# A change to a kernel

A Trainium2 kernel in raw Bass. Each change is traced through the code before it is run; then its result is given, and at the end why.

## The inputs

From the reference program:

~~~python
kernel_name = 'mk_gnn_resnorm_d4_gnn_r16_b71bc1'
~~~

The reference program's inputs, by name, type and shape:

~~~text
x: float32 [6250, 128]
src: int32 [106250]
dst: int32 [106250]
L0_gnn_lin_w: float32 [128, 128]
L0_gnn_lin_b: float32 [128]
L0_gnn_weight: float32 [3, 128, 128]
L0_gnn_w_ih: float32 [384, 128]
L0_gnn_w_hh: float32 [384, 128]
L0_gnn_b_ih: float32 [384]
L0_gnn_b_hh: float32 [384]
L1_gnn_hyperedge_weight: float32 [6250]
L1_gnn_W: float32 [128, 128]
L1_gnn_b: float32 [128]
L1_gnn_gamma: float32 [128]
L1_gnn_beta: float32 [128]
L2_gnn_kernel: float32 [128, 128]
L2_gnn_kernel1: float32 [128, 128]
L2_gnn_kernel2: float32 [128, 128]
L2_gnn_gamma: float32 [128]
L2_gnn_beta: float32 [128]
L3_gnn_We1: float32 [256, 128]
L3_gnn_be1: float32 [128]
L3_gnn_We2: float32 [128, 128]
L3_gnn_be2: float32 [128]
L3_gnn_Wn1: float32 [256, 128]
L3_gnn_bn1: float32 [128]
L3_gnn_Wn2: float32 [128, 128]
L3_gnn_bn2: float32 [128]
~~~

## The kernel

This version passes the check below. Parts that the changes do not touch are left out, as marked.

~~~python
import math
from contextlib import ExitStack
import concourse.bass as bass
from concourse import mybir
F32 = mybir.dt.float32
F32R = mybir.dt.float32r
F16 = mybir.dt.float16
BF16 = mybir.dt.bfloat16
I32 = mybir.dt.int32
I16 = mybir.dt.int16
U8 = mybir.dt.uint8
ALU = mybir.AluOpType
ACT = mybir.ActivationFunctionType
AX_X = mybir.AxisListType.X
P = 128
N = 6250
E = 106250
NB = (N + P - 1) // P
NBP = 52
NP = NBP * P
CB = 2
CN = CB * P
NODE_ITERS = NP // (2 * CN)
NC = 2 * NODE_ITERS
EC = 832
E_FULL = E // EC
CH = 8
NEAR_BLOCKS = 30
VB = NEAR_BLOCKS + 2 * NB
NEAR_FROM = NB - NEAR_BLOCKS
WINDOW = 4
T = -(-((E + VB * (P - 1)) // P) // (2 * CH)) * 2 * CH
CHUNKS = T // CH
SLOTS = 3
TP = -(-T // P) * P
KEY_BITS = 15
NEAR_RANKS, MIDDLE_RANKS = 3, 6
W = 132
SC = 16
EDGE_TILES = P * EC // P
PAD_NODE = NB * P
NODE_BITS = 13
TG = -(-T // P)
# ... lines 44 to 51 left out
EXT_BLOCKS = NBP - NB
assert (E - 1) // RUN <= NP - EXT
GROUPS = 13
GW = NP // GROUPS
NEAR_TO, MIDDLE_TO = (NEAR_RANKS - 1) * GW, (MIDDLE_RANKS - 1) * GW
SPOTS = 6
LOOPS = CHUNKS // SPOTS
# ... lines 59 to 65 stand in the diff
TURNS = NBP // KT
TW = KT * GW
ROW = NBP * GW
CELLS = GROUPS * P * ROW
assert CELLS % GW == 0 and CELLS & (1 << 17) - 1 == 0 and P * EC < 1 << 17
RING = 4
SL = 8
SLW = EC // SL
# ... lines 74 to 77 left out
assert HALO % SHIFTS == 0 and TRIES % 4 == 0 and RUN > SLW and SL * SLE == P * EC
# ... lines 79 to 87 left out
assert min(PIECES) > 8
# ... lines 89 to 106 left out
        self.sem, self.base = sem, base
def wait(eng, sem, value):
    if isinstance(value, int) and value <= 0:
        return
    if isinstance(sem, Count):
        eng.wait_ge(sem.sem, value + sem.base)
    else:
        eng.wait_ge(sem, value)
def turns(eng, count, body, peeled=1):
    for i in range(peeled):
        body(i)
    with eng.Fori(peeled, count) as i:
        body(i)
def gnn(nc, d):
    ctx = ExitStack()
    with ctx:
# ... lines 123 to 126 left out
        def dram(name, shape, dt=F32):
            return nc.dram_tensor(name, shape, dt, kind="Internal").ap()
# ... lines 129 to 133 left out
        lower_late, x_fm = sb_as("x_fm", "lower_late", [P, NP])
        acc = sb("acc", [P, NBP * W])
        stage_r, stage = sb_as("stage", "stage_r", [P, NBP * W])
        tiles_r, big = sb_as("big", "tiles_r", [P, 2 * NP])
        gather_idx = sb("gather_idx", [P, TP], I32)
        local = sb("local", [P, TP])
        block_of = sb("block_of", [P, T], I16)
        cell_at = sb("cell_at", [P, EC], I32)
        cell_val = sb("cell_val", [P, EC], F16)
        halves_of = big[:, NP + 14 * CN:NP + 14 * CN + NBP * 6].rearrange("p (b s) -> p b s", s=6)
        rows_r, rows = sb_as("rows", "rows_r", [P, 2 * CH, W])
        onehot = sb("onehot", [P, 2 * CH, P])
        idx_ring = sb("idx_ring", [P, 2 * SC], I32)
        val_ring = sb("val_ring", [P, 2 * SC], I32)
# ... lines 148 to 164 left out
        block_row, row_row = block_of[0:1, :], block_of[32:33, :]
        blank = w_hh.bitcast(BF16)[:, 0:WINDOW * P]
# ... lines 167 to 173 left out
        ext_i = sb("ext_i", [P, 24 + 2 * SL], I32)
        slab_f = sb("slab_f", [P, 6, SL])
        group_f = sb("group_f", [P, 2, GROUPS + 3])
        need = sb("need", [P, GROUPS + 3], I32)
        marks = sb("marks", [1, 4], I32)
# ... lines 179 to 181 left out
        acc_nm = acc[:, :].rearrange("p (b w) -> p b w", w=W)
        stage_nm = stage[:, :].rearrange("p (b w) -> p b w", w=W)
        stage_rows = stage[:, 0:NP].rearrange("p (b f) -> p b f", f=P)
        upper_rows = stage_r[:, 0:NP].rearrange("p (b f) -> p b f", f=P)
# ... lines 186 to 197 left out
        edge_b = [big[:, k * S8:(k + 1) * S8] for k in range(6)]
        packed, dst_s, src_s, int_a = [edge_a[k][:, 0:EC].bitcast(I32) for k in range(4)]
        bins = edge_a[6][:, 0:EC]
        slot_addr = edge_a[7][:, 0:EC].bitcast(I32)
        ee, ones_row, scan, prod, pos0 = [edge_b[k][:, 0:EC] for k in range(5)]
        mask = edge_b[5][:, 0:EC // 4].bitcast(U8)
        KEYS = SLW + HALO
        keyx = stage[:, NBP * W - SL * KEYS:NBP * W].rearrange("p (s c) -> p s c", s=SL)
        spill = big[:, 6 * S8:6 * S8 + HALO]
        assert 6 * S8 + HALO <= NP
        tail = NP + 14 * CN
        EQ_W = SHIFTS * SLW
        eq = [big[:, tail + k * EQ_W // 2:tail + (k + 1) * EQ_W // 2].bitcast(BF16)[:, 0:SHIFTS * SLW]
              .rearrange("p (m c) -> p m c", c=SLW) for k in range(4)]
        assert SHIFTS * SLW <= EQ_W
        h = tail + 4 * (EQ_W // 2)
        count_b, base = big[:, h:h + MASKB], big[:, h + MASKB:h + 2 * MASKB]
        tiny = big[:, h + 2 * MASKB:h + 2 * MASKB + 24]
        tiny_i = big[:, h + 2 * MASKB + 24:h + 2 * MASKB + 32].bitcast(I32)
        assert h + 2 * MASKB + 32 <= 2 * NP and EQ_W % 2 == 0
# ... lines 218 to 222 left out
        ahead = edge_a[3][:, 0:EC]
        place = edge_a[4][:, 0:EC]
        chunk = edge_a[5][:, 0:EC].bitcast(I32)
        col_v = edge_a[6][:, 0:EC].bitcast(I32)
        first = edge_a[7][:, 0:EC]
        extra_n, extra = edge_b[4][:, 0:EC], edge_b[5][:, 0:EC]
        tile_ge = big[:, NP + 6 * CN:NP + 6 * CN + TP]
        later_half = big[:, NP + 6 * CN + TP:NP + 6 * CN + TP + T // 2]
        far_half = big[:, NP + 6 * CN + TP + T // 2:NP + 6 * CN + TP + T]
        blk0_h = big[:, tail:tail + EC // 2].bitcast(F16)
        mask_h = [edge_b[2 + s][:, 0:EC // 2].bitcast(F16) for s in range(2)]
        assert 6 * CN + 2 * TP <= 14 * CN and EC <= TP
        slot_at, slot_val = gather_idx[:, 0:EC], local[:, 0:EC].bitcast(I32)
        hot_low, hot_block = onehot[:, 0:EXT_BLOCKS, :], onehot[:, EXT_BLOCKS:2 * EXT_BLOCKS, 0:NBP]
        pair_idx = sb("pair_idx", [P, TG], I32)
        pair_blk = sb("pair_blk", [P, TG])
        flag = sb("flag", [P, 1], I32)
        real_block = sb("real_block", [P, 1])
        early_need = sb("early_need", [1, ROW_PAIRS], I32)
# ... lines 242 to 246 left out
        assert 16 * P + SL * P + 1 + 4 * P <= NBP * W - SL * KEYS
# ... lines 248 to 251 left out
        assert 4 * len(BACK) <= 2 * CH
        rows_flat = rows[:, :, :].rearrange("p t w -> p (t w)")
        onehot_flat = onehot[:, :, :].rearrange("p t e -> p (t e)")
        zeros_h = rows_flat.bitcast(F16)[:, 0:TW]
        zeros_b = rows_flat.bitcast(BF16)[:, 0:GW]
        tile32 = [big[:, s * TW:(s + 1) * TW] for s in range(3)] + [rows_flat[:, 0:TW]]
        tile_r = [tiles_r[:, s * TW:(s + 1) * TW] for s in range(3)] + [rows_r[:, 0:TW]]
        raw_on = [onehot_flat.bitcast(F16)[:, s * TW:(s + 1) * TW] for s in range(2)]
        raw_big = raw_on + [big[:, tail + s * TW // 2:tail + (s + 1) * TW // 2].bitcast(F16) for s in range(2)]
        att_rows = x_fm[:, TW:TW + KT * P]
        raw_att = raw_on + [x_fm[:, s * TW // 2:(s + 1) * TW // 2].bitcast(F16) for s in range(2)]
        assert 3 * TW <= NP and 2 * CH * W >= TW and tail + TW <= 2 * NP
        ext_cut = big[:, NP:NP + DX]
        flips = [ps[:, 2 * q:2 * q + 2, :].rearrange("p b f -> p (b f)").bitcast(F16)
                 .rearrange("p (j m c) -> p j m c", j=KT, m=KT) for q in range(2)]
        turned = [big[:, at:at + TW // 2].bitcast(F16).rearrange("p (j m c) -> p j m c", j=KT, m=KT)
                  for at in [tail - (3 - s) * TW // 2 for s in range(3)] + [tail + TW]]
        assert tail - 3 * TW // 2 >= NP + DX and tail + 3 * TW // 2 <= 2 * NP and len(turned) == RING
        weight_sums = degree[:, :, :].rearrange("p t k -> p (t k)")[:, 0:GROUPS * NBP]
        weights_at = NP + DX
        weights_of = [big[:, weights_at + k * GW:weights_at + (k + 1) * GW] for k in range(2)]
        weighed_to = [big[:, at:at + GW] for at in [weights_at + k * GW for k in range(2, 2 + RING)] + [tail + TW, tail + TW + GW]]
        assert weights_at + (2 + RING) * GW <= tail and tail + TW + 2 * GW <= 2 * NP
        pairs_at = weights_at + 2 * GW
        pair_rows, pair_f, pair_src = [big[:, at:at + TP].rearrange("p (g e) -> p g e", g=TG)
                                       for at in (pairs_at, pairs_at + TP, tail + TW)]
        pair_h = pair_rows.rearrange("p g e -> p (g e)").bitcast(BF16)[:, 0:TP].rearrange("p (g e) -> p g e", g=TG)
        pair_rows, row_src = pair_rows.bitcast(I32), pair_src.bitcast(I32)
        whole, left = EDGE_ROWS // P, EDGE_ROWS % P
        assert whole + 1 < TG and left == P // 2
        assert pairs_at + 2 * TP <= tail and tail + TW + TP <= 2 * NP
        beside_at = TW + KT * P
        x3_cols = degree[:, :, :].rearrange("p t k -> p (t k)")[:, 0:KT * P]
        p_rows = [cell_at.bitcast(F32)[:, 0:KT * P], big[:, 3 * TW:3 * TW + KT * P]]
        assert TW + KT * P + 4 * CH * P <= NP and KT * P <= EC and 3 * TW + KT * P <= NP
        edges = dram("edges", (P * EC, 1), I32)
        hyper_row = dram("hyper_row", (NP, 1))
        relay_at = dram("relay_at", (RELAID * SLE, 1), I32)
# ... lines 290 to 296 stand in the diff
        table = dram("table", (NP, P))
        local_rows = dram("local_rows", (TP, P), BF16)
        degree_row = dram("degree_row", (NP, 1))
        stage_end = sem("stage_end")
        boundary = {}
        ended = {}
        def end_stage(eng, nc_eng, name=None):
            boundary[eng] = boundary.get(eng, 0) + 1
            if name:
                ended[name] = 4 * boundary[eng]
            nc_eng.drain().then_inc(stage_end, 1)
            eng.wait_ge(stage_end, 4 * boundary[eng])
        tile_landed = [sem(f"tile_landed{s}") for s in range(RING)]
        rows_opened = sem("rows_opened")
        made = {}
        def S(name):
            if name not in made:
# ... lines 314 to 320 stand in the diff
        rows_kept, tables_ready = [Count(S(name), NC * GRU_LAYERS) for name in ("n_ready", "r_ready")]
        turned_stored = [S(f"turned_stored{s}") for s in range(RING)]
        after_first = [Count(S(f"turned_stored{s}"), 16 * -(-(FIRST_TURNS - s) // RING)) for s in range(3)]
        weights_landed, table_stored = after_first[0:2], after_first[2]
        def weights_before(p, s):
            return (p - 1) * ((GROUPS + 1 - s) // 2)
        TURNED = ["_h0x", 0, 1, 2, "_hp", "_hr", "_x2", "_x3"]
# ... lines 328 to 336 left out
        def upper(out, value):
            return nc.vector.tensor_scalar(out.bitcast(I32), value.bitcast(I32), LOW, LOW, ALU.logical_shift_right,
                                           ALU.logical_shift_left)
        def rest(out, value, cut):
            return nc.vector.tensor_tensor(out, value, cut, ALU.subtract)
# ... lines 342 to 345 left out
        LIN_B, B_R, B_Z, B_IN, B_HN, HY_B, HY_G, HY_BE, AT_G, AT_BE, N1_B, SCALE, SHIFT = range(13)
        E2_B, MINUS_ONE, PLACE, EPS_COL = 17, 18, 20, 21
        def col(j):
            return cols[:, j:j + 1]
        ring_ohT = stage[:, 0:2 * CH * P].rearrange("p (t e) -> p t e", e=P)
        ring_e = stage[:, 2 * CH * P:4 * CH * P].rearrange("p (t e) -> p t e", e=P)
        targets_at = NP + (SLOTS + 2) * CH * P
# ... lines 353 to 361 stand in the diff
        hot_ring = [onehot[:, k * CH:(k + 1) * CH, :] for k in range(2)] + \
            [rows_flat[:, 0:CH * P].rearrange("p (t e) -> p t e", e=P)]
        degree_part = cell_at.bitcast(F32)[0:1, 0:GW]
# ... lines 365 to 371 stand in the diff
        iota_bank, node_bank = ps[:, 7, 0:P], ps[:, 4, :]
        block_regs = {}
        def registers(eng, which, table, per, c):
            if (eng, which) not in block_regs:
                block_regs[eng, which] = [eng.alloc_register(f"{which}{u}") for u in range(per)]
# ... lines 377 to 385 stand in the diff
        def groups(w):
            per = 512 // w
            return [(g, range(g * per, min((g + 1) * per, CH))) for g in range(-(-CH // per))]
        def psum_sum(h, u, w):
            per = 512 // w
            return ps[:, h * -(-CH // per) + u // per, (u % per) * w:(u % per + 1) * w]
        def turns_before(p):
# ... lines 393 to 395 left out
        def first_pass(eng, body):
            for n, g in enumerate(FIRST_ORDER):
                body(n, g, FIRST_ORDER[n - 1], TURNS * n, 0)
        def first_pass_ext(eng, body):
            for n, g in enumerate(FIRST_ORDER):
                body(n, g, FIRST_ORDER[n - 1], EXT_FROM + n, 0)
        def matrix(eng, p, body):
            before = turns_before(p)
            body(0, GROUPS - 1, before, 0)
            def groups_of(i):
                for n in range(LOOPED):
                    body(1 + n, LOOPED * i + n, before + TURNS * (1 + n), i)
            turns(eng, (GROUPS - 1) // LOOPED, groups_of)
# ... lines 409 to 415 left out
        def matrix_sp(p, sp):
# ... lines 417 to 422 left out
            def scale_load(s, g):
                sp.wait_ge(S("inverse_stored"), 16)
                sp.dma_start(weights_of[s], hyper_row[bass.ds(g * GW, GW), :].rearrange("c a -> a c")
                             .to_broadcast([P, GW])).then_inc(weights_landed[s].sem, 16)
            def body(n, g, first_turn, i):
                for t in range(TURNS):
# ... lines 429 to 432 left out
                    if t == 0 and p in WEIGHED:
                        sp.dma_start(weights_of[n % 2], hyper_row[bass.ds(g * GW, GW), :].rearrange("c a -> a c")
                                     .to_broadcast([P, GW])).then_inc(weights_landed[n % 2].sem, 16)
# ... lines 436 to 449 left out
        def landed(eng, first_turn, t, i, step=STEP):
            turn = first_turn + t
            eng.wait_ge(tile_landed[turn % RING], 16 * (turn // RING + 1) + 16 * (step // RING) * i)
        ALL, HEAD, REST = (0, KT), (0, 1), (1, KT)
        def first_sp(sp):
            tiles = adj_t[0:CELLS, :].rearrange("(r c) a -> r (c a)", c=ROW)
            def load(turn, g, t, blocks):
                wait(sp, S("cast_act"), turn - RING + 1)
                wait(sp, S("turned"), turn - RING + 1)
                span = slice(blocks[0] * GW, blocks[1] * GW)
                sp.dma_start(raw_tile(0, turn % RING)[:, span], tiles[g * P:(g + 1) * P, t * TW:(t + 1) * TW][:, span]
                             ).then_inc(tile_landed[turn % RING], 16)
            sp.wait_ge(S("need_ready"), 1)
            def group_there(g):
                sp.wait_ge(S("slab_done"), sp.value_load(need[0:1, g:g + 1], min_val=1, max_val=len(UNITS)))
            for n, g in enumerate(FIRST_ORDER):
                group_there(g)
                for t in range(TURNS):
                    load(TURNS * n + t, g, t, ALL if t < TURNS - 1 else HEAD)
            sp.wait_ge(S("at_ext"), 16 * EXT_BLOCKS)
            for n, g in enumerate(FIRST_ORDER):
                load(EXT_FROM + n, g, TURNS - 1, REST)
            group_there(FIRST_LAST)
            for t in range(TURNS):
                load(LAST_FROM + t, FIRST_LAST, t, ALL)
            for s in range(RING):
                sp.wait_ge(turned_stored[s], 16 * -(-(FIRST_TURNS - s) // RING))
        def first_act(act):
# ... lines 478 to 488 left out
            def body(n, g, before, first_turn, i):
                for t in range(TURNS):
# ... lines 491 to 494 left out
                    elif not (n == 0 and isinstance(i, int)):
                        store(first_turn + t - 2, STEP * i, before, TURNS + t - 2, (HEAD if t else ALL))
            def rows_behind(n, g, before, turn, i):
# ... lines 498 to 502 left out
                else:
                    store(turn - 1, LOOPED * i, before, TURNS - 1, REST)
# ... lines 505 to 515 left out
        def first_pe(pe):
# ... lines 517 to 539 left out
            def body(n, g, before, first_turn, i):
                wait(pe, S("group_out"), n - 1 + LOOPED * i)
                tiles_of(n, first_turn, i, NB)
            def rows_behind(n, g, before, turn, i):
# ... lines 544 to 561 left out
        def first_dve(dve):
# ... lines 563 to 576 left out
            def body(n, g, before, first_turn, i):
                for t in range(TURNS):
                    turned_out(first_turn + t, STEP * i, 16 * (STEP // RING) * i, g, t, ALL if t < TURNS - 1 else HEAD)
                    if t == 2 and not (n == 0 and isinstance(i, int)):
                        group_out(n - 1, before, first_turn + STEP * i)
# ... lines 582 to 589 left out
            def rows_behind(n, g, before, turn, i):
                turned_out(turn, LOOPED * i, 16 * (LOOPED // RING) * i, g, TURNS, REST)
                if not (n == 0 and isinstance(i, int)):
                    rows_added(n - 1, before, turn - 1, i)
# ... lines 594 to 749 left out
        def matrix_dve(p, dve):
            mode = MODES[p]
            def group_out(n, g, used, i=0):
# ... lines 753 to 763 left out
                nc.vector.tensor_copy(acc[:, bass.ds(g * KT * W, KT * W)].rearrange("p (a b w) -> p a b w", a=2, w=W)[:, :, :, 0:AW],
# ... lines 765 to 767 left out
            def att_inverse(q, g):
                of = bass.ds(g * KT, KT)
                step.chunk(q)
# ... lines 771 to 787 left out
            def att_normed(q, g):
                dve.wait_ge(S("at_deviation"), q + 1)
                step(nc.vector.reciprocal(small[:, 3, bass.ds(g * KT, KT)], small[:, 2, bass.ds(g * KT, KT)]))
                for b in range(KT):
                    blk = att_rows[:, b * P:(b + 1) * P]
                    last = nc.vector.tensor_scalar(blk, blk, mv_chunk[:, b // CB, b % CB, 0:1],
                                                   small[:, 3, bass.ds(g * KT + b, 1)], ALU.subtract, ALU.mult)
# ... lines 795 to 807 left out
            def pair_locals():
                for b in range(TG):
                    last = nc.vector.tensor_scalar(pair_f[:, b, :], pair_rows[:, b, :], pair_blk[:, b:b + 1], None, ALU.subtract)
# ... lines 811 to 814 left out
            def row_sources():
                for of, g in row_parts:
                    last = nc.vector.tensor_scalar(row_src[of, g, :], row_src[of, g, :], KEY_BITS, None, ALU.logical_shift_right)
                chain(dve)(last)
            def row_limits():
                for of, g in row_parts:
                    last = nc.vector.tensor_scalar(pair_src[of, g, :], row_src[of, g, :], float(N - 1), None, ALU.min)
                last.then_inc(S("pair_values"), 1)
            pair_steps = [pair_keys, pair_locals, pair_halves, row_sources, row_limits]
            def pairs_kept():
                dve.wait_ge(S("pair_flipped"), 1)
                for v, (out, most) in enumerate(((local, TP), (gather_idx, EDGE_ROWS))):
# ... lines 827 to 850 left out
            def body(n, g, first_turn, i):
                for t in range(TURNS):
# ... lines 853 to 878 left out
                    before = GROUPS - 1 if isinstance(i, int) and n == 1 else g - 1
                    if t == (5 if p == SCALED else 2) and n > 0:
                        group_out(n - 1, before, first_turn + STEP * i, i)
                        if mode == "att":
                            att_inverse(n - 1 + LOOPED * i, before)
                    if t == 3 and n > 0 and mode == "att":
                        att_added(n - 1 + LOOPED * i, before)
                    if t == 5 and n > 0 and mode == "att":
                        att_normed(n - 1 + LOOPED * i, before)
# ... lines 888 to 893 left out
        class Spot:
            def __init__(self, i, h, nodes_done=False):
                self.i, self.h = i, h
                self.nodes = not nodes_done and h == SPOTS - 1
                self.nodes_done = nodes_done
                self.u = self.chunk = SPOTS * i + h
                self.known = isinstance(i, int)
                self.par, self.hot, self.slot = h % 2, h % HOTS, h % SLOTS
                self.use = SPOTS // SLOTS * i + h // SLOTS
                self.pair = SPOTS // 2 * i + h // 2
                self.first = self.known and i == 0 and h == 0
                self.last = self.known and i == LOOPS - 1 and h == SPOTS - 1
            def after(self):
                return Spot(self.i, self.h + 1) if self.h + 1 < SPOTS else Spot(self.i + 1, 0)
            def before(self):
                return Spot(self.i, self.h - 1) if self.h else Spot(self.i - 1, SPOTS - 1)
            def q_bank(self, g):
# ... lines 911 to 918 stand in the diff
                    body(Spot(i, h, nodes_done))
            turn(0)
            with eng.Fori(1, GROUPS) as i:
                turn(i)
            with eng.Fori(GROUPS, LOOPS - 1) as i:
                turn(i, True)
            turn(LOOPS - 1, True)
        def rows_pool(pool):
            pool.wait_ge(S("pair_flipped"), 2)
# ... lines 928 to 935 stand in the diff
            for k in range(ROW_PAIRS):
                pool.wait_ge(table_stored.sem, pool.value_load(early_need[0:1, k:k + 1], min_val=table_stored.base + 16 * NEAR_RANKS,
                                                               max_val=table_stored.base + 16 * GROUPS))
                pool.sem_inc(rows_opened, 1)
                if k == BESIDE:
                    wait(pool, table_stored, 16 * GROUPS)
                    pool.wait_ge(S("weight_act"), KT * PASS_TURNS)
                to = pair_ring[k % 2 + 2 * (k >= BESIDE)]
# ... lines 944 to 946 left out
                    if u == CH + CH // 2 and k > 0:
                        stored(k - 1)
                    r = 2 * CH * k + u
                    nc.gpsimd.indirect_dma_start(to[:, u * P:(u + 1) * P], None, table[0:N, :],
                                                 bass.IndirectOffsetOnAxis(gather_idx[:, r:r + 1], 0)).then_inc(rows_in[k % 2].sem, 16)
            store(ROW_PAIRS - 1)
# ... lines 953 to 967 stand in the diff
                sp.dma_start(targets[spot.par], local_rows[bass.ds(CH * spot.chunk, CH), :].rearrange("(a t) e -> a (t e)", a=1)
                             .to_broadcast([P, CH * P])).then_inc(targets_landed[spot.par], 16)
                if spot.h == 1 and not spot.nodes_done:
# ... lines 971 to 985 stand in the diff
                h = spot.par
                out = ring_ohT[:, h * CH:(h + 1) * CH, :].rearrange("p t e -> p (t e)")
                wait(act, targets_landed[h], 16 * (spot.pair + 1))
                wait(act, S("q_given"), 2 * (spot.u - 2) + 2)
                nc.scalar.activation(out, targets[h], ACT.Abs, bias=col(PLACE)).then_inc(S("hot_distance"), 1)
                wait(act, S("hot_distance"), spot.u + 1)
                nc.scalar.activation(out, out, ACT.Relu, bias=ones[:, 0:1], scale=-1.0).then_inc(S("hot_turned"), 1)
            turned_hots(Spot(0, 0))
            def body(spot):
                h = spot.par
                if not spot.last:
                    turned_hots(spot.after())
# ... lines 998 to 1002 left out
                for g in range(2):
                    pre = ring_e[:, h * CH + 4 * g:h * CH + 4 * g + 4, :].rearrange("p t e -> p (t e)")
                    wait(act, S("edge_pre"), 2 * spot.u + g + 1)
                    nc.scalar.activation(pre, pre, ACT.Relu).then_inc(S("edge_act"), 1)
            edge_turns(act, body)
        def edge_pe(pe):
            def sums_of(spot):
                h = spot.par
                registers(pe, "window", window_table, CH // WINDOW, spot.chunk)
                column = tile_columns(pe, h)
                wait(pe, S("hot_ready"), spot.u + 1)
                for g in range(2):
# ... lines 1015 to 1018 left out
                    for u in range(WINDOW * g, WINDOW * (g + 1)):
                        last = nc.tensor.matmul(ps[:, 2 * h + g, bass.ds(column[u] * P, P)], ring_e[:, h * CH + u, :],
                                                hot_ring[spot.hot][:, u, :], start=False, stop=True, skip_group_check=True)
                    last.then_inc(S("summed"), 1)
            def node_half(spot):
                wait(pe, S("edge_pre"), 2 * spot.u)
# ... lines 1025 to 1027 left out
            def body(spot):
                h = spot.par
                registers(pe, f"block{h}", block_table, CH, spot.chunk)
                blk = kept(pe, f"block{h}")
# ... lines 1032 to 1034 left out
                for g in range(2):
                    wait(pe, S("edge_pre"), 2 * spot.u + g - 3 + 1)
                    for u in range(4 * g, 4 * g + 4):
                        last = nc.tensor.matmul(spot.q_bank(g)[:, (u % 4) * P:(u % 4 + 1) * P], ring_ohT[:, h * CH + u, :],
# ... lines 1039 to 1041 left out
                if not spot.first:
                    sums_of(spot.before())
# ... lines 1044 to 1049 left out
        def edge_dve(dve):
            def hots(spot):
                nc.vector.tensor_tensor(
                    hot_ring[spot.hot],
                    iota_bank.unsqueeze(1).to_broadcast([P, CH, P]),
                    local[:, bass.ds(CH * spot.chunk, CH)].unsqueeze(2).to_broadcast([P, CH, P]),
                    ALU.is_equal).then_inc(S("hot_ready"), 1)
            chain(dve)(nc.vector.tensor_copy(iota_bank, iota[:, :]))
            chain(dve)(nc.vector.memset(blank, 0.0))
            hots(Spot(0, 0))
# ... lines 1060 to 1090 stand in the diff
        def flip_pe(tag, pe, src, c, s, ready):
            taken, done = F("flip_taken", tag), F("flip_done", tag)
            wait(pe, ready, c + 1)
            wait(pe, taken, c - 1)
            for b in range(CB):
                last = nc.tensor.transpose(ps[:, 4 + s, b * P:(b + 1) * P], src[:, b * P:(b + 1) * P], ident[:, :])
            last.then_inc(done.sem, 1)
        class Steps:
            def __init__(self, eng, name, per_chunk, base=0):
                self.eng, self.sem, self.per, self.c, self.n = eng, S(name), per_chunk, 0, 0
                self.base = base
            def chunk(self, c):
                self.c, self.n = c, 0
            def __call__(self, ins):
                self.n += 1
                ins.then_inc(self.sem, 1)
                self.eng.wait_ge(self.sem, self.c * self.per + self.n + self.base)
# ... lines 1108 to 1112 left out
        def hold(eng):
            eng.sem_inc(S("held"), 1)
# ... lines 1115 to 1122 left out
        def last_stats_dve(dve, sem):
# ... lines 1124 to 1126 left out
            one(nc.vector.tensor_tensor(small[:, 0, :], mean_a, mean_b, ALU.subtract))
# ... lines 1128 to 1175 left out
        def batch_dve(n_done, dve, src, gamma, beta, scale, shift, first):
            one = chain(dve)
            hold(dve)
            for n in range(first, NST):
# ... lines 1180 to 1187 left out
            one(nc.vector.tensor_tensor(shift, beta, shift, ALU.subtract))
# ... lines 1189 to 1198 left out
        def tmp(j, s):
            return big[:, NP + (2 * j + s) * CN:NP + (2 * j + s + 1) * CN]
        def tmp_acc(j, s):
            return acc[:, (2 * j + s) * CN:(2 * j + s + 1) * CN]
        def zero_cells(act, out, g, name):
            nc.scalar.dma_start(out[g * P * ROW:(g + 1) * P * ROW, :].rearrange("(p k c) a -> p k (c a)", p=P, k=TURNS),
                                zeros_h.unsqueeze(1).to_broadcast([P, TURNS, TW])).then_inc(S(name), 16)
# ... lines 1206 to 1210 left out
        def _(sp):
# ... lines 1212 to 1245 left out
            sp.dma_start(ext_node.rearrange("(p c) a -> p (c a)", p=P), zeros_h[:, 0:2 * (DX // P + SL)].bitcast(I32))\
# ... lines 1247 to 1255 left out
            late = slice(KEPT * SLW, EC)
# ... lines 1257 to 1260 left out
            for k, w in enumerate(PIECES):
                of = slice(P * sum(PIECES[0:k]), P * sum(PIECES[0:k + 1]))
                to = slice(KEPT * SLW + sum(PIECES[0:k]), KEPT * SLW + sum(PIECES[0:k + 1]))
                for cells, kept in ((cell_at, relay_at), (cell_val, relay_val)):
                    sp.dma_start(cells[:, to], kept[of, :].rearrange("(p c) a -> p (c a)", c=w)).then_inc(S("relaid"), 16)
# ... lines 1266 to 1270 left out
            for p in range(GRU_LAYERS):
                if p == 0:
                    first_sp(sp)
                    sp.wait_ge(S("ext_stored"), 16 * (SL + EXT_BLOCKS))
                    sp.dma_start(hyper_row[EXT:NP, :].rearrange("(k p) a -> p (k a)", p=P), ext_w[:, :],
# ... lines 1276 to 1279 left out
                end_stage(sp, nc.sync, "first" if p == 0 else None)
# ... lines 1281 to 1284 left out
            for ap, src in ((w_att[:, 0:P], d["L2_gnn_kernel"]), (w_att[:, P:2 * P], d["L2_gnn_kernel1"]),
# ... lines 1286 to 1289 left out
                            (be1_rows, d["L3_gnn_be1"].rearrange("(a n) -> a n", a=1).to_broadcast([P, P]))):
# ... lines 1291 to 1306 left out
            sp.dma_start(bn2_rows, d["L3_gnn_bn2"].rearrange("(a n) -> a n", a=1).to_broadcast([P, P]))\
# ... lines 1308 to 1325 left out
        def _(pool):
# ... lines 1327 to 1337 left out
            step(nc.gpsimd.memset(rows[:, :, :], 0.0))
# ... lines 1339 to 1377 left out
            with pool.If(pool.value_load(flag[0:1, 0:1], min_val=0, max_val=E)):
                for r, out in enumerate((edges_half, edges)):
                    pool.wait_ge(S("addr_ready"), r + 1)
                    def scatter(i, r=r, out=out):
                        turn = EC // SC * r + i
# ... lines 1383 to 1391 left out
                    with pool.Fori(0, EC // SC) as i:
                        scatter(i)
                    if r == 0:
                        nc.gpsimd.dma_start(packed, edges_half.rearrange("(p c) a -> p (c a)", c=EC))\
# ... lines 1396 to 1405 left out
            def zeroed(at):
                pool.wait_ge(S("zeroed"), pool.value_load(need[P - 1:P, at:at + 1], min_val=1, max_val=len(ZEROED)))
# ... lines 1408 to 1440 left out
            pool.wait_ge(stage_end, ended["first"])
# ... lines 1442 to 1459 left out
            nc.gpsimd.dma_start(row_src[0:left, whole, :], row_of[whole * P:EDGE_ROWS, :]).then_inc(S("pairs_in"), 16)
            rows_pool(pool)
        @block.scalar
        def _(act):
# ... lines 1464 to 1472 left out
            blank = (NP - NEAR_TO) // (P * KT)
            nc.scalar.dma_start(table[NEAR_TO:NP, :].rearrange("(p a c) f -> p a (c f)", a=blank, p=P),
                                zeros_h.bitcast(F32)[:, 0:KT * P].unsqueeze(1).to_broadcast([P, blank, KT * P])
# ... lines 1476 to 1547 left out
            for i in range(NODE_ITERS):
                wait(act, Q("gru_upper", 2), i + 1)
                nc.scalar.copy(upper_rows[:, i * 2 * CB:(i + 1) * 2 * CB, :].rearrange("p b f -> p (b f)"),
                               big[:, NP + i % 2 * 4 * P:NP + (i % 2 + 1) * 4 * P]).then_inc(Q("gru_copied", 2).sem, 1)
# ... lines 1552 to 1575 left out
            def product_out(c, s):
                act.wait_ge(S("hy_product"), c + 1)
                nc.scalar.activation(big[:, cslice(c)], ps[:, s, 0:CN], ACT.Identity, bias=col(HY_B))\
# ... lines 1579 to 1588 left out
            def hyper_relu(i):
                for s in range(2):
                    c = 2 * i + s
                    wait(act, F("flip_done", "_hr"), c - 1)
                    nc.scalar.activation(tmp(0, s), big[:, cslice(c)], ACT.Relu,
# ... lines 1594 to 1640 left out
            for c in range(REAL_CHUNKS):
                wait(act, F("flip_done", "_x3"), c + 1)
                if c == beside_at // CN:
                    wait(act, rows_kept, BESIDE)
# ... lines 1645 to 1670 left out
        def _(pe):
# ... lines 1672 to 1681 left out
            with pe.If(pe.value_load(flag[0:1, 0:1], min_val=0, max_val=E)):
# ... lines 1683 to 1809 left out
            for g in range(TG):
                last = nc.tensor.matmul(ps[:, 3, T // 2 + 2 * g:T // 2 + 2 * g + 2], tile_ge[:, g * P:(g + 1) * P],
# ... lines 1812 to 1814 left out
            for j in range(2):
                nc.tensor.matmul(ps[:, 4 + j, 0:T // 2], diag, tile_ge[:, j * (T // 2):(j + 1) * (T // 2)], start=True, stop=True)
                last = nc.tensor.matmul(ps[:, 2 + j, 0:T // 2], sel_blocks[:, :],
                                        tile_ge[:, j * (T // 2):(j + 1) * (T // 2)], start=True, stop=True)
# ... lines 1819 to 1954 left out
        def _(dve):
# ... lines 1956 to 1966 left out
            def steps_up(step, asked):
# ... lines 1968 to 1970 left out
                step(nc.vector.tensor_tensor(slabs(prod)[:, :, 1:], slabs(dst_s)[:, :, 1:], slabs(dst_s)[:, :, 0:SLW - 1],
                                             ALU.subtract))
            def steps_at_edges(step):
                step(nc.vector.tensor_tensor(slabs(prod)[:, :, 0], first_dst, ps[:, 3, 0:SL], ALU.subtract))
# ... lines 1975 to 1992 left out
            with dve.If(dve.value_load(flag[0:1, 0:1], min_val=0, max_val=E)):
# ... lines 1994 to 1996 left out
                for r in range(2):
                    if r == 1:
                        dve.wait_ge(S("half_in"), 16)
                        sort(nc.vector.tensor_scalar(int_a, packed, (1 << NODE_BITS) - 1, 7, ALU.bitwise_and,
                                                     ALU.logical_shift_right))
                    sort(nc.vector.tensor_copy(bins, int_a))
                    with dve.Fori(0, MASKB) as b:
                        counts = Steps(dve, "sort_counts", 1, MASKB * r)
                        counts.chunk(b)
# ... lines 2006 to 2015 left out
                    with dve.Fori(0, MASKB) as b:
                        rank = Steps(dve, "sort_ranks", 4, 4 * MASKB * r)
                        rank.chunk(b)
# ... lines 2019 to 2025 left out
                sort(nc.vector.tensor_scalar(src_s, packed, NODE_BITS, None, ALU.logical_shift_right))
# ... lines 2027 to 2042 left out
            def keys(lo, hi):
                of = span_of(lo, hi)
                carried = ps[:, 3, lo:hi].unsqueeze(2).to_broadcast([P, hi - lo, SLW])
                step(nc.vector.tensor_tensor(slabs(ahead)[:, lo:hi, :], slabs(scan)[:, lo:hi, :], carried, ALU.max))
                step(nc.vector.tensor_tensor(ahead[:, of], ahead[:, of], ee[:, of], ALU.subtract))
                step(nc.vector.tensor_scalar(chunk[:, of], ahead[:, of], -1.0 / RUN, 0.001, ALU.mult, ALU.add))
                step(nc.vector.scalar_tensor_tensor(place[:, of], chunk[:, of], -float(RUN), ahead[:, of], ALU.mult, ALU.subtract))
                step(nc.vector.tensor_scalar(prod[:, of], place[:, of], 0.0, float(RUN), ALU.is_lt, ALU.mult))
                step(nc.vector.tensor_tensor(place[:, of], place[:, of], prod[:, of], ALU.add))
                step(nc.vector.tensor_tensor(chunk[:, of], ee[:, of], place[:, of], ALU.subtract))
                step(nc.vector.tensor_scalar(chunk[:, of], chunk[:, of], 1023, NODE_BITS, ALU.bitwise_and, ALU.logical_shift_left))
                step(nc.vector.tensor_tensor(chunk[:, of], chunk[:, of], src_s[:, of], ALU.bitwise_or))
                nc.vector.tensor_scalar(keyx[:, lo:hi, 0:SLW], slabs(chunk)[:, lo:hi, :], 1.0, None, ALU.add
# ... lines 2056 to 2066 left out
            def same_keys(n, meanwhile=None):
                for r in range(TRIES):
# ... lines 2069 to 2073 left out
                    nc.vector.tensor_tensor(eq[done % 4], own_keys(n).unsqueeze(1).to_broadcast([P, SHIFTS, SLW]),
                                            bass.AP(behind.tensor, behind.offset, [behind.ap[0], [1, SHIFTS], [1, SLW]]),
                                            ALU.is_equal).then_inc(S("same_ready"), 1)
            ee_i, behind_lo = prod.bitcast(I32), chunk
            behind_hi = ahead
            t_a, t_b, t_c = edge_a[0][:, 0:EC], place, prod
            t_ai, t_bi, t_ci = [t.bitcast(I32) for t in (t_a, t_b, t_c)]
            def cells(out, at_col, at_row, of):
                step(nc.vector.tensor_scalar(t_ai[:, of], at_row[:, of], P - 1, None, ALU.bitwise_and))
                step(nc.vector.tensor_scalar(t_bi[:, of], at_row[:, of], 7, None, ALU.logical_shift_right))
                step(nc.vector.scalar_tensor_tensor(t_c[:, of], t_ai[:, of], float(NBP), t_bi[:, of], ALU.mult, ALU.add))
                step(nc.vector.tensor_scalar(t_ai[:, of], at_col[:, of], 9, None, ALU.logical_shift_right))
                step(nc.vector.scalar_tensor_tensor(t_b[:, of], t_ai[:, of], float(P * NBP), t_c[:, of], ALU.mult, ALU.add))
                step(nc.vector.tensor_tensor(t_b[:, of], t_b[:, of], behind_hi[:, of], ALU.subtract))
                step(nc.vector.tensor_tensor(t_b[:, of], t_b[:, of], first[:, of], ALU.mult))
# ... lines 2089 to 2091 left out
                step(nc.vector.tensor_tensor(t_b[:, of], t_ci[:, of], behind_lo[:, of], ALU.subtract))
                step(nc.vector.tensor_tensor(t_b[:, of], t_b[:, of], first[:, of], ALU.mult))
                step(nc.vector.tensor_tensor(t_ci[:, of], t_b[:, of], behind_lo[:, of], ALU.add))
                step(nc.vector.tensor_tensor(out[:, of], t_ai[:, of], t_ci[:, of], ALU.bitwise_or))
            def extra_chunks(lo, hi):
# ... lines 2097 to 2103 left out
                step(nc.vector.tensor_scalar(scan[:, of], dst_s[:, of], float(N), None, ALU.is_lt))
            def columns(lo, hi, asked):
# ... lines 2106 to 2111 left out
                step(nc.vector.tensor_tensor(extra_base[:, at], extra_to[:, at], extra_ends[:, at], ALU.subtract))
                step(nc.vector.tensor_tensor(extra_base[:, at], extra_base[:, at], ps[:, 3, SL + lo:SL + hi], ALU.add))
                step(nc.vector.tensor_scalar(extra_ends[:, at], extra_base[:, at], float(EXT - 1), None, ALU.add))
                step(nc.vector.tensor_tensor(slabs(prod)[:, at, :], slabs(extra_n)[:, at, :],
                                             extra_ends[:, at].unsqueeze(2).to_broadcast([P, hi - lo, SLW]), ALU.add))
                step(nc.vector.tensor_tensor(prod[:, of], prod[:, of], dst_s[:, of], ALU.subtract))
                step(nc.vector.scalar_tensor_tensor(prod[:, of], ahead[:, of], -float(RUN), prod[:, of], ALU.is_le, ALU.mult))
# ... lines 2119 to 2121 left out
                step(nc.vector.tensor_scalar(ee_i[:, of], ee_i[:, of], 9, None, ALU.logical_shift_right))
                step(nc.vector.tensor_scalar(behind_hi[:, of], ee_i[:, of], float(CELLS // GW), None, ALU.add))
            def sets_needed():
                ends = [GW * (max(g for g in groups_zeroed if g < GROUPS - 1) + 1) for groups_zeroed in ZEROED[:2]]
                above = group_f[:, 1, 0:2]
                step(nc.vector.tensor_scalar(above, last_dst[:, 0:2], float(ends[0]), 1.0, ALU.is_ge, ALU.add))
                step(nc.vector.scalar_tensor_tensor(above, last_dst[:, 0:2], float(ends[1]), above, ALU.is_ge, ALU.add))
                step(nc.vector.tensor_copy(need[:, GROUPS:GROUPS + 2], above))
            def units_needed():
# ... lines 2131 to 2138 left out
                step(nc.vector.tensor_scalar(marks_f[:, 3:4], marks_f[:, 2:3], float(GW * (GROUPS - 1)), None, ALU.is_ge))
                step(nc.vector.scalar_tensor_tensor(marks_f[:, 3:4], extra_to[0:1, SL - 1:SL], 0.0, marks_f[:, 3:4],
                                                    ALU.is_gt, ALU.max))
                step(nc.vector.tensor_scalar(marks_f[:, 3:4], marks_f[:, 3:4], float(len(UNITS) - 1), None, ALU.add))
# ... lines 2143 to 2147 left out
            for n in range(SL):
# ... lines 2149 to 2162 left out
                after = ps[:, 4 + n % 2, 0:4 * SLW].rearrange("p (m c) -> p c m", c=SLW)
                step(nc.vector.tensor_reduce(first[:, slab(n)], after, AX_X, ALU.add))
                step(nc.vector.tensor_scalar(cell_val[:, slab(n)], first[:, slab(n)], 1.0, None, ALU.add))
                dve.wait_ge(S("spill_added"), n + 1)
                step(nc.vector.scalar_tensor_tensor(first[:, slab(n)], ps[:, 6 + n % 2, 0:SLW], 0.0, scan[:, slab(n)],
# ... lines 2168 to 2176 left out
            step(nc.vector.tensor_tensor(where, extra_base, unused, ALU.subtract))
# ... lines 2178 to 2180 left out
            behind_near, far, key_i = edge_a[0][:, 0:EC], col_v.bitcast(F32), ahead.bitcast(I32)
            near_all, far_before, from_far = tiny[0:1, 10:11], first, edge_b[4][:, 0:EC]
            middle, backward = edge_b[4][:, 0:EC], edge_b[5][:, 0:EC].bitcast(I32)
            step(nc.vector.tensor_scalar(behind_near, src_s, float(NEAR_TO), None, ALU.is_ge))
            step(nc.vector.scalar_tensor_tensor(behind_near, dst_s, float(NEAR_FROM * P), behind_near, ALU.is_lt, ALU.max))
            step(nc.vector.tensor_scalar(far, src_s, float(MIDDLE_TO), None, ALU.is_ge))
# ... lines 2187 to 2193 left out
            def counted_all(counted, flags, given):
# ... lines 2195 to 2197 left out
                step(nc.vector.tensor_tensor(extra_base, extra_to, extra_ends, ALU.subtract))
                step(nc.vector.tensor_tensor(extra_base, extra_base, ps[:, 3, 2 * CN - SL:2 * CN], ALU.add))
                step(nc.vector.tensor_scalar(extra_ends[:, 0:1], extra_to[:, SL - 1:SL], -1.0, float(P * EC), ALU.mult, ALU.add))
# ... lines 2201 to 2261 left out
            nc.vector.tensor_tensor(tiny[:, 7:8], tiny[:, 3:4], tiny[:, 6:7], ALU.subtract).then_inc(S("sums_asked"), 1)
# ... lines 2263 to 2546 left out
~~~

## The check

Each version is built for the chip and then run in the instruction-level simulator with its race detector on. The run must end, and the outputs must be finite and agree with the reference within bounds. A version can fail by a data race, a semaphore race, a deadlock, NaN or inf, wrong values, a read of memory that it has not written, or a refusal by the build. The simulator fills memory that was never written with NaN and refuses most reads of bytes that still belong to an earlier tile. The race detector takes semaphore waits and drains, with what follows from them, as order. Queue order serves between TensorE's matmuls and transposes, except in the row-tile case below; on another engine it does not order a compute instruction's write after an earlier compute instruction's read, whatever the distance. It also counts as data races, when nothing orders them, two engines on one PSUM bank and 32-partition quadrant, reads included; two matmuls from different row tiles of one tiling mode into one bank and quadrant; and two Pool instructions in which different Q7 cores both read or both write the same 16 partitions, the cores being counted from each operand's start partition. A wait on an engine's compute instruction covers its earlier compute instructions. Most reads of SBUF or PSUM bytes last written under another tensor's name are refused, padding included.

## Change 1, to the kernel above

~~~diff
--- before.py
+++ after.py
@@ -59,7 +59,7 @@
 EDGE_ROWS = P * EC // P
 ROW_GROUPS = EDGE_ROWS // CH
 ROW_PAIRS = ROW_GROUPS // 2
-BESIDE = 20
+BESIDE = 18
 assert CHUNKS == SPOTS * LOOPS and EDGE_ROWS == 2 * CH * ROW_PAIRS and GROUPS < LOOPS and BESIDE % 2 == 0
 assert VB * P + P <= 1 << KEY_BITS and KEY_BITS + 13 < 31 and VB <= P
 KT = 4
@@ -290,7 +290,7 @@
         relay_val = dram("relay_val", (RELAID * SLE, 1), F16)
         edges_half = dram("edges_half", (P * EC, 1), I32)
         edges_halves = dram("edges_halves", (P * EC, 1), I32)
-        edge_rows = dram("edge_rows", (EDGE_ROWS, P, P))
+        edge_rows = dram("edge_rows", (P, EDGE_ROWS * P))
         adj_t = dram("adj_t", (CELLS + P * EC, 1), F16)
         adj_s = dram("adj_s", (CELLS, 1), F16)
         ext_node = dram("ext_node", (DX + SL * P, 1), I32)
@@ -314,7 +314,7 @@
                 made[name] = sem(name)
             return made[name]
         targets_landed = [S(f"targets_landed{k}") for k in range(2)]
-        half_landed = [S(f"half_landed{k}") for k in range(2 * SLOTS)]
+        span_landed = [S(f"span_landed{k}") for k in range(SLOTS)]
         halves_written = [Count(S(f"at_written{k}"), 16 * sum(UNITS[k::2])) for k in range(2)]
         rows_in = [Count(halves_written[k].sem, halves_written[k].base + 16 * SLW * (SL // 2)) for k in range(2)]
         rows_out = Count(S("pairs_in"), 16 * (TG + 2))
@@ -353,9 +353,9 @@
         targets = [big[:, targets_at + k * CH * P // 2:targets_at + (k + 1) * CH * P // 2].bitcast(BF16) for k in range(2)]
         assert 6 * CH * P <= NBP * W and (SLOTS + 3) * CH * P + T // WINDOW <= NP
         pair_ring = [x_fm[:, beside_at + k * 2 * CH * P:beside_at + (k + 1) * 2 * CH * P] for k in range(2)] +             [big[:, NP + SLOTS * CH * P:NP + (SLOTS + 2) * CH * P], stage[:, 4 * CH * P:6 * CH * P]]
-        row_ring = [big[:, NP + k * CH * P:NP + (k + 1) * CH * P].rearrange("p (t f) -> p t f", f=P) for k in range(SLOTS)]
-        row_table = rows_flat[32:33, CH * P:CH * P + T].bitcast(I32)
-        need_table = rows_flat[32:33, CH * P + T:CH * P + T + CHUNKS].bitcast(I32)
+        row_ring = [big[:, NP + k * CH * P:NP + (k + 1) * CH * P] for k in range(SLOTS)]
+        slot_table = rows_flat[32:33, CH * P:CH * P + T].bitcast(I32)
+        need_table, span_table = [big[32:33, 2 * NP - (2 - k) * CHUNKS:2 * NP - (1 - k) * CHUNKS].bitcast(I32) for k in range(2)]
         HOTS = 3
         block_table = rows_flat[0:1, CH * P:CH * P + T].bitcast(I32)
         window_table = big[0:1, 2 * NP - T // WINDOW:2 * NP].bitcast(I32)
@@ -365,7 +365,7 @@
         node_given, node_kept = Count(S("hid_ready"), 0), Count(S("hid_copied"), 0)
         hid_given, hid_kept = Count(S("hid_ready"), GROUPS), Count(S("hid_copied"), GROUPS)
         hid_added = Count(S("added"), 2 * CHUNKS)
-        assert CH * P + T + CHUNKS <= 2 * CH * W and GW <= EC and SPOTS % HOTS == 0 and SPOTS % 2 == 0
+        assert CH * P + T <= 2 * CH * W and 2 * CHUNKS <= T // WINDOW and GW <= EC and SPOTS % HOTS == 0 and SPOTS % 2 == 0
         assert SPOTS % SLOTS == 0 and 2 * SPOTS % 3 == 0
         r_rows = big[:, NP:2 * NP]
         q_nm = big[:, 0:NP]
@@ -377,9 +377,11 @@
             eng.load(block_regs[eng, which], table[0:1, bass.ds(per * c, per)])
         def kept(eng, which):
             return [eng.snap(r, min_val=0, max_val=NB - 1) for r in block_regs[eng, which]]
-        def half_windows(eng, c):
-            registers(eng, "window", window_table, CH // WINDOW, c)
-            return kept(eng, "window")
+        def load_slots(eng, spot):
+            registers(eng, f"slot{spot.par}", slot_table, CH, spot.chunk)
+            registers(eng, f"window{spot.par}", window_table, CH // WINDOW, spot.chunk)
+        def slots_of(eng, spot):
+            return [eng.snap(r, min_val=0, max_val=CH - 1) for r in block_regs[eng, f"slot{spot.par}"]]
         def tile_columns(eng, par):
             block, window = kept(eng, f"block{par}"), kept(eng, "window")
             return [(block[u] - window[u // WINDOW]).with_bounds(min_val=0, max_val=WINDOW - 1) for u in range(CH)]
@@ -911,8 +913,8 @@
                 return ps[:, 4 + (2 * self.h + g) % 3, :]
             def rows(self):
                 return row_ring[self.slot]
-            def wait_rows(self, eng, g):
-                wait(eng, half_landed[2 * self.slot + g], 64 * (self.use + 1))
+            def wait_rows(self, eng):
+                wait(eng, span_landed[self.slot], 16 * (self.use + 1))
         def edge_turns(eng, body):
             def turn(i, nodes_done=False):
                 for h in range(SPOTS):
@@ -928,8 +930,8 @@
             pool.wait_ge(S("pairs_ready"), 3)
             def store(k):
                 wait(pool, rows_in[k % 2], 16 * 2 * CH * (k // 2 + 1))
-                nc.gpsimd.dma_start(edge_rows[2 * CH * k:2 * CH * (k + 1)].rearrange("r p f -> p r f"),
-                                    pair_ring[k % 2 + 2 * (k >= BESIDE)].rearrange("p (r f) -> p r f", f=P)).then_inc(rows_out.sem, 16)
+                nc.gpsimd.dma_start(edge_rows[:, 2 * CH * P * k:2 * CH * P * (k + 1)], pair_ring[k % 2 + 2 * (k >= BESIDE)]
+                                    ).then_inc(rows_out.sem, 16)
             def stored(k):
                 wait(pool, rows_out, 16 * (k + 1))
                 pool.sem_inc(rows_kept.sem, 1)
@@ -953,15 +955,16 @@
             stored(ROW_PAIRS - 1)
         def edge_tables(dve):
             one = chain(dve)
-            one(nc.vector.tensor_copy(row_table, row_row))
-            one(nc.vector.tensor_scalar(need_table, row_table[:, CH - 1::CH], 4, None, ALU.logical_shift_right))
+            one(nc.vector.tensor_copy(slot_table, row_row))
+            one(nc.vector.tensor_scalar(need_table, slot_table[:, CH - 1::CH], 4, None, ALU.logical_shift_right))
+            one(nc.vector.tensor_scalar(span_table, slot_table[:, ::CH], float(EDGE_ROWS - CH), None, ALU.min))
             one(nc.vector.tensor_scalar(need_table, need_table, float(rows_kept.base + 1), None, ALU.add))
+            slots = slot_table.rearrange("p (c u) -> p c u", u=CH)
+            one(nc.vector.tensor_tensor(slots, slots, span_table.unsqueeze(2).to_broadcast([1, CHUNKS, CH]), ALU.subtract))
             one(nc.vector.tensor_copy(block_table, block_row))
             one(nc.vector.tensor_reduce(window_table, block_row.rearrange("p (w t) -> p w t", t=WINDOW), AX_X, ALU.min))
             dve.sem_inc(tables_ready.sem, 1)
-        row_regs = []
         def edge_sp(sp):
-            row_regs.extend(sp.alloc_register(f"row{u}") for u in range(CH))
             wait(sp, tables_ready, 1)
             def body(spot):
                 wait(sp, S("hot_turned"), spot.u - 1)
@@ -971,15 +974,12 @@
                     wait(sp, node_given, spot.i)
                     sp.dma_start(degree_part, degree_row[bass.ds(spot.i * GW, GW), :].rearrange("(a n) o -> a (n o)", a=1)
                                  ).then_inc(S("sp_moved"), 16)
-                sp.load(row_regs, row_table[0:1, bass.ds(CH * spot.chunk, CH)])
-                rows = [sp.snap(r, min_val=0, max_val=EDGE_ROWS - 1) for r in row_regs]
+                first = sp.value_load(span_table[0:1, bass.ds(spot.chunk, 1)], min_val=0, max_val=EDGE_ROWS - CH)
                 sp.wait_ge(rows_kept.sem, sp.value_load(need_table[0:1, bass.ds(spot.chunk, 1)], min_val=rows_kept.base + 1,
                                                         max_val=rows_kept.base + ROW_PAIRS))
                 sp.sem_inc(rows_opened, 1)
                 wait(sp, S("edge_pre"), 2 * (spot.u - SLOTS) + 2)
-                for u in range(CH):
-                    sp.dma_start(row_ring[spot.slot][:, u, :], edge_rows[bass.ds(rows[u], 1), :, :].rearrange("a p f -> p (a f)")
-                                 ).then_inc(half_landed[2 * spot.slot + u // WINDOW], 16)
+                sp.dma_start(row_ring[spot.slot], edge_rows[:, bass.ds(first * P, CH * P)]).then_inc(span_landed[spot.slot], 16)
             edge_turns(sp, body)
         def edge_act(act):
             def turned_hots(spot):
@@ -1060,31 +1060,35 @@
             chain(dve)(nc.vector.memset(acc[:, :], 0.0))
             def gathered(spot):
                 h = spot.par
+                slots = slots_of(dve, spot)
                 for g in range(2):
                     wait(dve, S("q_given"), 2 * spot.u + g + 1)
-                    spot.wait_rows(dve, g)
-                    nc.vector.tensor_tensor(
-                        ring_e[:, h * CH + 4 * g:h * CH + 4 * g + 4, :].rearrange("p t e -> p (t e)"), spot.q_bank(g),
-                        spot.rows()[:, 4 * g:4 * g + 4, :].rearrange("p t f -> p (t f)"), ALU.add).then_inc(S("edge_pre"), 1)
-            def add_of(spot, g, window):
+                    if g == 0:
+                        spot.wait_rows(dve)
+                    for u in range(4 * g, 4 * g + 4):
+                        last = nc.vector.tensor_tensor(ring_e[:, h * CH + u, :], spot.q_bank(g)[:, (u % 4) * P:(u % 4 + 1) * P],
+                                                       spot.rows()[:, bass.ds(slots[u] * P, P)], ALU.add)
+                    last.then_inc(S("edge_pre"), 1)
+            def add_of(spot, g):
+                window = kept(dve, f"window{spot.par}")
                 wait(dve, S("summed"), 2 * spot.u + g + 1)
                 wait(dve, S("added"), 2 * spot.u + g)
                 dst = acc[:, bass.ds(window[g] * P, WINDOW * P)]
                 nc.vector.tensor_tensor(dst, ps[:, 2 * spot.par + g, :], dst, ALU.add).then_inc(S("added"), 1)
+            load_slots(dve, Spot(0, 0))
             def body(spot):
-                if not spot.first:
-                    window = half_windows(dve, spot.before().chunk)
                 gathered(spot)
                 if not spot.first:
-                    add_of(spot.before(), 0, window)
+                    add_of(spot.before(), 0)
                 if not spot.last:
                     hots(spot.after())
                 if not spot.first:
-                    add_of(spot.before(), 1, window)
+                    add_of(spot.before(), 1)
+                if not spot.last:
+                    load_slots(dve, spot.after())
                 if spot.last:
-                    window = half_windows(dve, spot.chunk)
-                    add_of(spot, 0, window)
-                    add_of(spot, 1, window)
+                    add_of(spot, 0)
+                    add_of(spot, 1)
             edge_turns(dve, body)
         def tslot(s):
             return ps[:, 4 + s, 0:CN]
~~~

### Trace

1. The hunks in order.
 - `BESIDE` goes from 20 to 18. It touches the choice of `pair_ring` buffer, the pool's extra waits and act's wait on `rows_kept`.
 - `edge_rows` becomes `(P, EDGE_ROWS * P)` in DRAM.
 - Six `half_landed` semaphores become three `span_landed`.
 - `row_ring` becomes flat. `row_table` becomes `slot_table`. `need_table` moves to `big[32:33, ...]`, beside a new `span_table`.
 - The space assert changes.
 - `load_slots` and `slots_of` replace `half_windows`, with register sets per parity on DVE.
 - `wait_rows` waits once per chunk for 16.
 - The pool's `store` writes a column range.
 - `edge_tables` computes span and slots.
 - `edge_sp` issues one DMA of eight rows per chunk instead of eight DMAs of one row.
 - `edge_dve` adds tile by tile through `slots[u]`.

2. Constants. NB = 49, VB = 128, T = 960, CHUNKS = 120, EDGE_ROWS = 832, ROW_PAIRS = 52, NP = 6656, LOOPS = 20. CH * P = 1024.

3. Space of the moved tables. `need_table` is `big[32:33, 13072:13192]` and `span_table` is `13192:13312`. `window_table` is `big[0:1, 13072:13312]`, the same columns on partition 0. `targets` ends at NP + 5120 + 1024 = 12800 and `row_ring` at NP + 3072, so neither meets 13072. `pair_src` spans NP + 5632 to NP + 6656 and has held these columns, on partition 0 too, so the ordering that `window_table` needs covers full-partition users alike. Writers and readers both use the name `big`. Whether an omitted line writes partition 32 of that tail during the edge phase is not printed.

4. `edge_tables` order. `slot_table` is copied first, and `need_table` takes the raw row of tile 8c+7 shifted by 4. `span_table` takes min(row of tile 8c, 824). The base + 1 is added to need, and only then are the slots reduced by the span in place. `one` chains each step, so need is not taken from reduced slots. Both SBUF inputs of the subtraction start at partition 32, one quadrant. The shapes are [1, 120, 8] against a broadcast [1, 120, 8]. This closes.

5. Are slots within 0..7? The tiles number up to 960 against 832 rows, and old code took one row per tile with `max_val=EDGE_ROWS - 1`. `need_table` reads only tile 8c+7 for the chunk, which presumes rows that never fall. A row that straddles virtual blocks is visited by one tile per block, so the step from tile to tile is 0 or 1. Eight tiles therefore reach at most first + 7. With the clamp at 824 the slot is at most 831 - 824 = 7. The filling of `row_row` is left out, but the printed bounds fit.

6. DMA bounds and layout. Store k writes columns 2048k..2048k+2047; k = 51 ends at 106496 = 832 * 128. The load starts at first * 128, at most 105472, and 1024 more ends exactly at 106496. `pair_ring` holds row r of partition p at r*128+f, which the new layout keeps. Values agree.

7. `span_landed`. Slot 0 is used at u = 0, 3, 6. Use 0 waits for 16, use 1 for 32. SP reissues at u = 3 after `edge_pre` >= 2*(3-3)+2 = 2, which follows all reads of chunk 0, since `last.then_inc` covers the earlier adds of its half. One DMA is in flight per slot semaphore. At u = 119 the slot is 2, use 39, wait 640. This closes for the ring.

8. Registers on DVE. `load_slots(Spot(0,0))` fills parity 0. At u = 0, `gathered` uses parity 0, then parity 1 is loaded for u = 1. At u = 1, `gathered` uses parity 1, `add_of(before)` uses window0, and only afterwards is parity 0 loaded again. At a middle turn, h = 5 hands over to h = 0 of the next i with parity 0, which fits. At u = 119, window0 serves the previous chunk and window1 its own. Each `tensor_tensor` has a single PSUM input and a row slice in SBUF, which is legal.

9. `BESIDE` = 18 is even. Pairs 0..17 use `x_fm`; from k = 18 the beside buffers follow the waits on `table_stored` and `weight_act`. Act waits for 18 kept rows before overwriting `x_fm` at `beside_at`, exactly the pairs stored from there. Consistent.

10. Does the wait on `rows_kept` cover every byte the new DMA reads? The need is base + 1 + (row of tile 8c+7 >> 4). The old DMAs read only rows named by tiles, all at or below that row. The new DMA reads first..first+7 whatever the tiles name. With a straddled row inside the chunk, the last tile's row is below first + 7. Take tiles naming rows 9,10,11,12,12,13,14,15: need is 15 >> 4 = 0, so SP waits for base + 1, pair 0 kept. The DMA reads rows 9..16, and row 16 lies in pair 1, columns 2048..4095.

11. Is pair 1 ordered by something else? `stored(0)` increments `rows_kept` in pool iteration k = 1 at u = 12, after `rows_out` reaches 16. `store(1)` waits for `rows_in` of pair 1, whose last gathers (u = 12..15) come after that increment. So reaching base + 1 precedes even the issue of pair 1's store. The other SP waits are `hot_turned`, `edge_pre`, `node_given` and `tables_ready`. `edge_pre` follows loads of earlier chunks, which need no higher pair; act's wait for `BESIDE` may cover low pairs through the node work. For pairs above 18 nothing printed carries order: a chunk ending at row 16k-1 waits for pair k-1 only, while its DMA reads row 16k.

12. Does the data produce such chunks? Up to 127 block transitions spread over 120 chunks give about one repeat per chunk. A chunk is struck when its first + 7 passes a multiple of 16 that its last row does not. At roughly one repeat and a boundary every 16 rows, about seven chunks of 120 are struck, some of them past pair 18. The clamp at 824 matters only at the end and also reads whole spans. A struck read either meets pair k's store in flight or precedes it; the unused slot is never added, so values stay right, but the DRAM access pair is unordered.

13. Could it surface otherwise? If the pair was never written yet, the DMA reads unwritten DRAM. The same missing wait causes that. The unordered pair of DRAM read and DRAM write exists on every schedule, while the unwritten read depends on timing, so the race ranks first. Registers, slots, layout and ring waits closed. The forecast is a data race on `edge_rows` between SP's span load and Pool's next `store`.

Verdict before the run: it fails with a data race (chance of passing: 22 in 100).

### Result

The version failed with a data race.

~~~text
RaceCondition: Single-core race (core 0)
READ(edge_rows) without proper synchronization with prior op WRITE(edge_rows) that updates pairs_in to 464, but this READ only waited on pairs_in >= 448. Both are SDMA packets (numbered per (queue, engine) ring, over the whole run, in the order their producers registered them): prior is packets on SWDGE queue 0 (qPoolDynamic) engines 0,1,2,3,4,5,6,7,8,9,10,11,12,13,14,15 (#2014 on engine 0); current is packets on HWDGE queue of SP (qSPDynamicHW) engines 0,1,2,3,4,5,6,7,8,9,10,11,12,13,14,15 (#1251 on engine 0): different DMA queues, and nothing but a waited semaphore orders packets across queu [cut]
Prior Instruction I-11992 :  PL DMACopy wait:S[at_written0]>=15424 out=[dt.float32@edge_rows_set+36864:[[106496, 128], [1, 2048]]] in=[dt.float32@big_set+9728:[[13312, 128], [1, 2048]]] queue=qPoolDynamic mode=Copy oob_is_err=True cce_op=AluOpType.bypass single_packet=False ant_dge_precooked=False  update:S[pairs_in]+=16
Current Instruction I-4682 :  SP DMACopy out=[dt.float32@big_set+8704:[[13312, 128], [1, 1024]], R64[SP_bcreg0_lo:SP_bcreg0_hi]] in=[dt.float32@edge_rows_set:R[SP_tmp_4680][[106496, 128], [1, 1024]], R64[SP_bcreg0_lo:SP_bcreg0_hi]] queue=qSPDynamicHW mode=Copy oob_is_err=True cce_op=AluOpType.bypass single_packet=False ant_dge_precooked=True  update:S[span_landed2]+=16
~~~

## Trying a fix

Steps 10 to 12 found this: the write at +36864 is pair 18's store, raising `pairs_in` (base 160) to 464, while SP's span load is covered only to 448, pair 17. `need_table` must follow the span's last row, `span_table` + 7, clamp included.

~~~diff
--- before.py
+++ after.py
@@ -957,6 +957,7 @@
             one = chain(dve)
             one(nc.vector.tensor_copy(slot_table, row_row))
-            one(nc.vector.tensor_scalar(need_table, slot_table[:, CH - 1::CH], 4, None, ALU.logical_shift_right))
             one(nc.vector.tensor_scalar(span_table, slot_table[:, ::CH], float(EDGE_ROWS - CH), None, ALU.min))
+            one(nc.vector.tensor_scalar(need_table, span_table, float(CH - 1), None, ALU.add))
+            one(nc.vector.tensor_scalar(need_table, need_table, 4, None, ALU.logical_shift_right))
             one(nc.vector.tensor_scalar(need_table, need_table, float(rows_kept.base + 1), None, ALU.add))
             slots = slot_table.rearrange("p (c u) -> p c u", u=CH)
~~~

The need becomes the pair of row first + 7, so every store that the load reads is kept first; at first = 824 it is 831 >> 4 = 51, still within `ROW_PAIRS`. The add and the shift are separate chained steps on small I32 values. Pool's printed waits show no dependence on the edge ring, so a later wait should not deadlock. The main risk is an unprinted user of the moved tables' bytes that the first race hid. Chance of passing: 77 in 100.

The patched version passed the check.

The run confirms that the wait on the pair of row first + 7 closes the race and that no other fault shows under this check; the patched version was not run on a chip. The patch cures the missing order and keeps the single span load. A chunk whose last named row lies one pair lower than its span's last row now waits for one pair more. No printed line shows another place to mend.

## Why change 1 failed

The deciding rule is that only a waited semaphore orders packets across these two queues. The message says so, and the Trainium skill's page "DMA: Bandwidth & Descriptors" agrees: a DMA that reads what another wrote needs the writer's completion semaphore. Before the change each DMA read one named row, none above that of tile 8c+7, so the old need covered them all.

On a chip the load could bring stale bytes of row 288. `slots_of` selects only rows that tiles name, so, provided rows never fall (the filling of `row_row` is omitted), those bytes are never added. Only the checker objects; not run.

The trace in hindsight. The forecast was right, by the real cause. Steps 10 and 11 decided it: the wait follows the last named row while the DMA reads first + 7, and nothing else orders the next pair. Step 11's "for pairs above 18" is too narrow, since it leaves out pair 18: act's wait counts 18 kept pairs, 0 to 17, and the message shows the race at pair 18 itself. Step 9's "18 kept rows" are likewise 18 kept pairs. Step 12's "either meets pair k's store in flight or precedes it" is false: the read may also come after the store has landed, and it is unordered all the same. The failing run settles that this data has a chunk crossing into pair 18, and the pass of the patched version that the need was the whole fault under this check. Step 12's "about seven chunks" is an estimate, and step 5's bound rests on the omitted filling of `row_row`. Step 13's unwritten read was not shown.

To carry over. When several indexed DMAs become one span load, recompute the readiness wait from the last row the span reads, not the last row used, and include repeated indices and the clamp.
